# A change to a kernel

A Trainium2 kernel in Tile. Each change is traced through the code before it is run; then its result is given, and at the end why.

## The inputs

From the reference program:

~~~python
kernel_name = 'mk_seq_postln_d4_jaxref_r8_ac17f0'
~~~

The reference program's inputs, by name, type and shape:

~~~text
L0_attn_x: float32 [8, 256, 128]
L0_attn_ig_w: float32 [8, 16, 16]
L0_attn_ig_b: float32 [8, 16]
L0_attn_ag_w: float32 [8, 16, 16]
L0_attn_ag_b: float32 [8, 16]
L0_attn_a_param: float32 [128]
L0_ffn_wqkv: float32 [2, 128, 1536]
L0_ffn_q_scale: float32 [2, 64]
L0_ffn_k_scale: float32 [2, 64]
L0_ffn_wo: float32 [2, 512, 128]
L0_ffn_ln_g: float32 [2, 128]
L0_ffn_ln_b: float32 [2, 128]
L0_ffn_w1: float32 [2, 128, 682]
L0_ffn_b1: float32 [2, 682]
L0_ffn_w2: float32 [2, 341, 128]
L0_ffn_b2: float32 [2, 128]
L1_attn_W_in: float32 [128, 512]
L1_attn_conv_w: float32 [256, 1, 4]
L1_attn_conv_b: float32 [256]
L1_attn_W_xproj: float32 [256, 33]
L1_attn_w_dt: float32 [256]
L1_attn_b_dt: float32 [256]
L1_attn_A_log: float32 [256, 16]
L1_attn_D_param: float32 [256]
L1_attn_W_out: float32 [256, 128]
L1_ffn_w_router: float32 [128, 32]
L1_ffn_w_gate: float32 [32, 128, 128]
L1_ffn_w_up: float32 [32, 128, 128]
L1_ffn_w_down: float32 [32, 128, 128]
L2_attn_la_wqs: float32 [16, 128, 64]
L2_attn_la_wks: float32 [16, 128, 64]
L2_attn_la_wvs: float32 [16, 128, 64]
L2_attn_la_pw: float32 [1024, 128]
L2_attn_la_pb: float32 [128]
L2_attn_la_g: float32 [128]
L2_attn_la_b: float32 [128]
L2_attn_lf_w1: float32 [128, 512]
L2_attn_lf_b1: float32 [512]
L2_attn_lf_w2: float32 [512, 128]
L2_attn_lf_b2: float32 [128]
L2_attn_lf_g: float32 [128]
L2_attn_lf_b: float32 [128]
L2_attn_sa_wqs: float32 [16, 128, 64]
L2_attn_sa_wks: float32 [16, 128, 64]
L2_attn_sa_wvs: float32 [16, 128, 64]
L2_attn_sa_pw: float32 [1024, 128]
L2_attn_sa_pb: float32 [128]
L2_attn_sa_g: float32 [128]
L2_attn_sa_b: float32 [128]
L2_attn_pf_w1: float32 [128, 512]
L2_attn_pf_b1: float32 [512]
L2_attn_pf_w2: float32 [512, 128]
L2_attn_pf_b2: float32 [128]
L2_attn_pf_g: float32 [128]
L2_attn_pf_b: float32 [128]
L2_ffn_router_w: float32 [8, 128]
L2_ffn_rg: float32 [8, 128, 512]
L2_ffn_ru: float32 [8, 128, 512]
L2_ffn_rd: float32 [8, 512, 128]
L2_ffn_sg: float32 [128, 1024]
L2_ffn_su: float32 [128, 1024]
L2_ffn_sd: float32 [1024, 128]
L3_attn_w_qkv: float32 [128, 384]
L3_attn_w_o: float32 [128, 128]
L3_attn_log_xi: float32 [16]
L3_ffn_weight: float32 [128, 128]
L3_ffn_alpha: float32 [1]
L3_ffn_bias: float32 [128]
~~~

## The kernel

This version passes the check below. Parts that the changes do not touch are left out, as marked.

~~~python
from collections import deque
from contextlib import ExitStack, contextmanager
from itertools import chain
import numpy as np
import concourse.bass as bass
import concourse.tile as tile
from concourse import mybir
from concourse.masks import make_identity
from concourse._compat import with_exitstack
F32 = mybir.dt.float32
BF = mybir.dt.bfloat16
I32 = mybir.dt.int32
# ... lines 13 to 15 left out
PSUM = bass.MemoryType.PSUM
DRAM = bass.MemoryType.DRAM
P = 128
B = 8
S = 256
T = B * S
NT = T // P
EPS = 1e-5
NEG = -1.0e30
_V = {}
def _vcols():
    n = 0
    def add(name, k=1):
# ... lines 29 to 54 left out
    add("bias")
# ... lines 56 to 59 left out
def _tables():
    f = np.float32
    cols, n = [], 0
    def add(name, a):
        nonlocal n
        a = np.asarray(a, f)
        _C[name] = (n, n + a.shape[1])
        n += a.shape[1]
        cols.append(a)
# ... lines 69 to 79 left out
    tiles = lambda a: a.reshape(2, P, 64).transpose(1, 0, 2).reshape(P, P)
# ... lines 81 to 83 left out
    c3, s3 = np.cos(th), np.sin(th)
    cc, ss = np.ones((P, S), f), np.zeros((P, S), f)
    for h in range(16):
        if (h % 4) >> 1 & 1:
            for m in range(4):
                for odd in range(2):
                    cc[8 * h + 2 * m + odd] = c3[:, m]
                    ss[8 * h + 2 * m + odd] = s3[:, m] if odd else -s3[:, m]
    add("c3", cc)
    add("s3", ss)
# ... lines 94 to 101 left out
    def madd(name, a):
        nonlocal m
        a = np.asarray(a, f)
        _M[name] = (m, m + a.shape[1])
        m += a.shape[1]
        mcols.append(a)
# ... lines 108 to 118 left out
def _layout(d):
    d = {k: np.asarray(v) for k, v in d.items()}
    f = np.float32
    out = {}
    out["x"] = d["L0_attn_x"].reshape(T, P).T
    vec = np.zeros((P, _V["n"]), f)
    def put(name, a):
        a = np.asarray(a).reshape(-1)
# ... lines 127 to 139 left out
    put("convw", d["L1_attn_conv_w"].reshape(2, P, 4).transpose(0, 2, 1))
# ... lines 141 to 144 left out
    put("alog", d["L1_attn_A_log"].reshape(2, P, 16).transpose(0, 2, 1))
# ... lines 146 to 151 left out
    for r in range(3):
        vec[r::64, _V["lxi"] : _V["lxi"] + 4] = d["L3_attn_log_xi"].reshape(2, 8)[:, 1::2]
    put("alpha", np.repeat(d["L3_ffn_alpha"], P))
    put("bias", d["L3_ffn_bias"])
# ... lines 156 to 158 left out
    for h in range(8):
        r = slice(16 * h, 16 * h + 16)
        wg[r, 0, r] = d["L0_attn_ig_w"][h]
        wg[r, 1, r] = d["L0_attn_ag_w"][h]
    out["wg"] = wg.reshape(P, 2 * P)
    def chunks(w):
# ... lines 165 to 167 left out
        return a.reshape(k, P, -1).transpose(1, 0, 2).reshape(P, -1)
    scales = [d["L0_ffn_" + n] for n in ("q_scale", "k_scale")]
    out["qks"] = np.stack([a for s in scales for a in (s, np.roll(s, 32, 1))], 1).reshape(1, 512)
# ... lines 171 to 176 left out
    out["w1"] = np.concatenate(
        [d["L1_attn_W_in"], chunks(d["L1_attn_W_xproj"]), chunks(d["L1_attn_W_out"]), d["L1_ffn_w_router"], d["L2_ffn_router_w"].T], 1
    )
    for n in ("gate", "up", "down"):
        out[f"e1{n}"] = d[f"L1_ffn_w_{n}"]
    lay, ffn = [], []
    for a, m in (("la", "lf"), ("sa", "pf")):
        for n in ("wqs", "wks", "wvs"):
            lay.append(chunks(d[f"L2_attn_{a}_{n}"].transpose(0, 2, 1).reshape(1024, P)))
        lay.append(chunks(d[f"L2_attn_{a}_pw"]))
        ffn += [d[f"L2_attn_{m}_w1"], chunks(d[f"L2_attn_{m}_w2"])]
# ... lines 188 to 193 stand in the diff
    w = d["L3_attn_w_qkv"]
    pairs = w[:, :256].reshape(P, -1, 2)[:, :, ::-1].reshape(P, 256)
    out["w3"] = np.concatenate([w, pairs, d["L3_attn_w_o"], d["L3_ffn_weight"].T], 1)
    return {k: np.ascontiguousarray(v) for k, v in out.items()}
def interleave(gens, depth, lag, follow=None, follow_lag=0.0, extra=()):
    gens, live, t0 = list(gens), [], 0.0
    waiting, free, second = deque(), 0.0, [[0.0, g] for g in extra]
    while gens or live or second or waiting:
        while gens and len(live) < depth:
            live.append([t0, gens.pop(0)])
            t0 += lag
        while waiting and len(second) < 2:
            t, value = waiting.popleft()
            second.append([max(t, free), follow(value)])
# ... lines 208 to 211 left out
        except StopIteration as end:
# ... lines 213 to 217 left out
            if follow:
                waiting.append((t0, end.value))
def on_pe(gens, depth, extra=()):
    gens, live, free = list(gens), [[0.0, g] for g in extra], 0.0
    depth += len(live)
    while gens or live:
        while gens and len(live) < depth:
            live.append([free, gens.pop(0)])
# ... lines 226 to 234 left out
class _Kernel:
    def __init__(self, ctx, tc, ins, out):
        self.tc, self.nc, self.ins, self.out = tc, tc.nc, ins, out
# ... lines 238 to 240 left out
        self.right = lambda name, scope=ctx, bufs=1: scope.enter_context(
            tc.tile_pool(reuse_waits="tile", name=name, bufs=bufs, side="right")
# ... lines 243 to 245 left out
        self.dram = pool("dram", space=DRAM)
# ... lines 247 to 250 left out
        n = ins["w0"].shape[1] // 2
        self.w0 = self.right("w0", self.scope).tile([P, 2, n], F32, name="w_local")
        self.x = self.xs.tile([P, T], F32, tag="x", name="x_in")
        nc.sync.dma_start(self.x, ins["x"])
# ... lines 255 to 257 left out
        self.one = const.tile([P, 1], F32, name="one")
        nc.gpsimd.memset(self.one, 1.0)
        self.wg = const.tile([P, 2, P], F32, name="wg")
        nc.sync.dma_start(self.wg, ins["wg"].rearrange("p (a b) -> p a b", a=2))
        self.vec = const.tile([P, _V["n"]], F32, name="vec")
        nc.sync.dma_start(self.vec, ins["vec"])
        self.rot = const.tile([P, 512], F32, name="rot_table")
        nc.sync.dma_start(self.rot, ins["cst"][:, slice(*_C["rot"])])
        r = slice(_C["iota32"][0], _C["n"])
        self.rt = const.tile([P, r.stop - r.start], F32, name="route_tables")
        nc.sync.dma_start(self.rt, ins["cst"][:, r])
        self.msk = const.tile([P, _M["n"]], BF, name="msk")
        nc.gpsimd.dma_start(self.msk, ins["msk"])
        self.ident = const.tile([P, P], F32, name="ident")
        make_identity(nc, self.ident)
        self.centre = const.tile([P, P], F32, name="centre")
        nc.vector.tensor_scalar(self.centre, self.ident, -1.0 / P, None, ALU.add)
        self.identb = const.tile([P, P], BF, name="identb")
        nc.vector.tensor_copy(self.identb, self.ident)
# ... lines 277 to 287 left out
        self.gate2 = const.tile([P, 2, NT], F32, name="gate2")
# ... lines 289 to 291 left out
        for l in range(2):
            nc.sync.dma_start(self.w0[:, l, :], ins["w0"][:, l * n : (l + 1) * n])
        self.w1 = const.tile([P, ins["w1"].shape[1]], F32, name="w1")
        nc.sync.dma_start(self.w1, ins["w1"])
        self.places = [self.dram.tile([2560, P], F32, name=f"places{i}") for i in range(2)]
        self.scatters = [], []
    def v(self, name, j=0, n=1):
        c = _V[name] + j
        return self.vec[:, c : c + n]
# ... lines 301 to 308 left out
    def banks(self, **tags):
        with self.tc.tile_pool(reuse_waits="tile", name="ps", bufs=1, space=PSUM) as self.ps:
            self.tags = tags
            yield
    def psum(self, tag="M", name="ps", n=512):
        return self.ps.tile([P, n], F32, tag=tag, name=name, bufs=self.tags[tag])
    def mm(self, out, lhsT, rhs, start=True, stop=True):
        return self.nc.tensor.matmul(out, lhsT, rhs, start=start, stop=stop)
    def issue_after(self, later, earlier):
        for i in later:
            self.tc.add_manual_dep(
                i.ins,
                earlier.ins.name,
                mybir.DependencyInfo(mybir.DependencyClass.NoSync, mybir.DependencyReason.DATA),
                reason="issue order",
            )
    def wait_for(self, later, earlier):
        self.tc.add_manual_dep(
            later.ins,
            earlier.ins.name,
            mybir.DependencyInfo(mybir.DependencyClass.Sync, mybir.DependencyReason.DATA),
            reason="rows of one tensor",
        )
    def exp_ln(self, last=None):
        i = self.nc.scalar.preload_act_table_set("natural_log_exp_and_others")
        if last is not None:
            self.issue_after([i], last)
        self.tc.keep_in_program_order(i)
        return i
    def layernorm(self, *args, **kw):
        for _ in self.layernorm_steps(*args, **kw):
            pass
    def layernorm_steps(self, pool, src, dst, eps=EPS, tag="ln", steps=False):
        nc = self.nc
        n = src.shape[-1]
        if not steps and n <= S:
            ps = self.psum(name="ln")
            xc, var = ps[:, 0:n], ps[:, S : S + n]
            self.mm(xc, self.centre, src)
            sq = pool.tile([P, n], F32, tag=tag + "sq", name="ln_sq", bufs=2)
            nc.scalar.activation(sq, xc, AF.Square)
            self.mm(var, self.mean, sq)
            rs = pool.tile([P, n], F32, tag=tag + "rs", name="ln_rs", bufs=2)
            nc.scalar.activation(rs, var, AF.Ln, bias=eps)
            nc.scalar.activation(rs, rs, AF.Exp, scale=-0.5)
            nc.vector.tensor_mul(dst, xc, rs)
            return
        mean = self.psum(name="ln_mean")[:, :n]
        self.mm(mean, self.mean, src)
        xc = pool.tile([P, n], F32, tag=tag + "xc", name="ln_xc")
        nc.vector.tensor_sub(xc, src, mean)
        sq = pool.tile([P, n], F32, tag=tag + "sq", name="ln_sq")
        nc.scalar.activation(sq, xc, AF.Square)
        yield
        var = self.psum(name="ln_var")[:, :n]
        self.mm(var, self.mean, sq)
        rs = pool.tile([P, n], F32, tag=tag + "rs", name="ln_rs")
        nc.scalar.activation(rs, var, AF.Ln, bias=eps)
# ... lines 367 to 372 stand in the diff
        nc.vector.tensor_reduce(nm, sc, AX.X, ALU.max, negate=True)
        e = work.tile([P, groups, keys], F32, tag=tag, name="e")
        sm = small.tile([P, groups], F32, tag="sm", name="sm")
        for g in range(groups):
            nc.scalar.activation(e[:, g, :], sc[:, g, :], AF.Exp, bias=nm[:, g : g + 1], accum_out=sm[:, g : g + 1])
        rc = small.tile([P, groups], F32, tag="rc", name="rc")
        nc.vector.reciprocal(rc, sm)
        return e, rc
    def transposed(self, work, src, tag="pt"):
        pt = self.psum("B", "pt")
        for j in range(4):
            self.last = self.nc.tensor.transpose(pt[:, j * P : (j + 1) * P], src[:, j * P : (j + 1) * P], self.ident)
# ... lines 385 to 387 left out
    def rglru(self):
        nc, tc = self.nc, self.tc
        self.y = self.xs.tile([P, T], F32, tag="x", name="x_rglru")
        with tc.tile_pool(reuse_waits="tile", name="l0", bufs=1) as w, tc.tile_pool(reuse_waits="tile", name="l0t", bufs=2) as wk:
# ... lines 392 to 396 left out
            self.cleared = [
                nc.sync.dma_start(p.rearrange("(p g a) d -> p g (a d)", g=5, p=P), zero.unsqueeze(1).to_broadcast([P, 5, 512]))
# ... lines 399 to 403 left out
    def rglru_group(self, b0, tiles, work):
        nc = self.nc
        cols = slice(b0 * S, (b0 + 4) * S)
# ... lines 407 to 409 left out
        gx, ga, sh, pp = tiles
        flat = lambda a: a.rearrange("p b s -> p (b s)")
        nc.gpsimd.memset(sh[:, :, 0:1], 1.0)
        for i in range(2):
            bs = slice(2 * i, 2 * i + 2)
            for k, (dst, bias) in enumerate(((gx, "igb"), (ga, "agb"))):
                ps = self.psum("M", "gate")
                self.mm(ps, self.wg[:, k, :], flat(x[:, bs]))
                last = nc.scalar.activation(flat(dst[:, bs]), ps, AF.Sigmoid, bias=self.v(bias))
# ... lines 419 to 421 left out
        nc.scalar.activation(sh[:, :, 1:S], ga[:, :, 0 : S - 1], AF.Exp, scale=c1)
        nc.scalar.activation(ga, ga, AF.Exp, scale=c2)
        for b in range(4):
            nc.vector.tensor_tensor_scan(pp[:, b], sh[:, b], self.zero.to_broadcast([P, S]), 1.0, ALU.mult, ALU.add)
# ... lines 426 to 428 left out
        nc.scalar.activation(ga, ga, AF.Ln)
        nc.scalar.activation(ga, ga, AF.Exp, scale=0.5)
# ... lines 431 to 435 left out
        for b in range(4):
            nc.vector.tensor_tensor_scan(ga[:, b], self.one.to_broadcast([P, S]), gx[:, b], 0.0, ALU.mult, ALU.add)
# ... lines 438 to 443 left out
    def softplus(self, pool, src, n, tag, scale=1.0, bias=0.0):
        nc = self.nc
        e = pool.tile([P, n], F32, tag=tag + "e", name="sp_e")
        nc.scalar.activation(e, src, AF.Abs, scale=scale, bias=bias)
        nc.scalar.activation(e, e, AF.Exp, scale=-1.0)
        l = pool.tile([P, n], F32, tag=tag + "l", name="sp_l")
        nc.scalar.activation(l, e, AF.Ln, bias=1.0)
# ... lines 451 to 454 left out
        nc.scalar.activation(t, src, AF.Relu, scale=scale, bias=bias)
        nc.vector.tensor_add(l, l, t)
        return l
    def shift(self, dst, src):
        nc = self.nc
        nc.gpsimd.tensor_copy(dst[0:64, :], src[0:64, :])
        nc.gpsimd.memset(dst[64:P, 0:1], 0.0)
        nc.scalar.copy(dst[64:P, 1:S], src[64:P, 0 : S - 1])
    def local_qk(self, l, h, w, rot, work, local, small, pools):
        nc = self.nc
        ss = small.tile([P, 4, 8], F32, tag="ss", name="ss")
        rn = small.tile([P, 4, 8], F32, tag="rn", name="rn")
        ts = []
        for n in range(2):
            for t in range(2):
# ... lines 470 to 473 left out
                nc.vector.tensor_reduce(ss[:, 2 * n + t, :], sq, AX.X, ALU.add)
                t1 = local.tile([P, 8, 64], F32, tag="t1", name="t1", bufs=3)
                t2 = local.tile([P, 8, 2, 32], F32, tag="t2", name="t2", bufs=3)
                table = lambda k: rot[:, l, 2 * n + k, t, :].unsqueeze(1).to_broadcast([P, 8, 64])
# ... lines 478 to 480 left out
                ts.append((t1, t2.rearrange("p h a d -> p h (a d)")))
                yield 2.0
            r = slice(2 * n, 2 * n + 2)
            nc.gpsimd.tensor_scalar(ss[:, r], ss[:, r], 1e-24, None, ALU.max)
            nc.scalar.activation(rn[:, r], ss[:, r], AF.Ln, scale=65536.0)
            nc.scalar.activation(rn[:, r], rn[:, r], AF.Exp, scale=-0.5)
            dst = pools.tile([P, 4, S], F32, tag="qk"[n], name="qk"[n])
            for t in range(2):
                t1, t2 = ts.pop(0)
# ... lines 490 to 492 left out
                if n:
                    nc.gpsimd.tensor_tensor(t1, t1, rn[:, 2 + t, :].unsqueeze(2).to_broadcast([P, 8, 64]), ALU.mult)
                for c in range(4):
                    cols = slice(c * P, (c + 1) * P)
                    nc.tensor.transpose(ps[:, cols], f1[:, cols], self.ident)
                nc.scalar.copy(dst[:, :, t * P : (t + 1) * P], ps.rearrange("p (c t) -> p c t", c=4))
            if n:
                k = dst
            else:
                q = dst
            yield 1.5
        return q, k, rn
    def local_attention(self, l, h, w, rot, work, local, small, pools):
        nc = self.nc
        q, k, rn = yield from self.local_qk(l, h, w, rot, work, local, small, pools)
        v = pools.tile([P, 3, 512], F32, tag="v", name="v")
        for a in range(3):
            ps = self.psum("Q", "vps")
            self.mm(ps, h[:, 64 * a : 64 * a + P], w[:, l, 1024:1536])
            nc.scalar.copy(v[:, a, :], ps)
        yield 1.5
        ot = pools.tile([P, 4, S], F32, tag="ot", name="ot")
        parts = (((0, P, 0, 0),), ((128, 64, 64, 1), (192, 64, 128, 2)))
        for t in range(2):
            mask = self.m("band")[:, t * P : (t + 1) * P].unsqueeze(1).to_broadcast([P, 4, P])
# ... lines 518 to 520 left out
            for g in range(4):
                for q0, n, k0, _ in parts[t]:
                    for j in range(2):
                        r = slice(64 * j, 64 * j + 64)
# ... lines 525 to 532 left out
            for j in range(2):
                for g in range(4):
                    nc.scalar.activation(
                        e[:, j, g, :], scs[:, j, g, :], AF.Exp, bias=nm[:, j, g : g + 1], scale=rq[:, j, g : g + 1], accum_out=sm[:, j, g : g + 1]
# ... lines 537 to 539 left out
            nc.gpsimd.tensor_tensor(e, e, rc.unsqueeze(3).to_broadcast([P, 2, 4, P]), ALU.mult)
            yield 4.0
            pts = [self.transposed(local, e[:, j].rearrange("p g k -> p (g k)")) for j in range(2)]
            o = self.psum("M", "o").rearrange("p (c t) -> p c t", c=4)
            for g in range(4):
                for q0, n, _, a in parts[t]:
                    qs = slice(q0 - t * P, q0 - t * P + n)
# ... lines 547 to 549 left out
            nc.scalar.copy(ot[:, :, t * P : (t + 1) * P], o)
            yield 3.0
        return ot
    def local_block(self, l, x, w, rot, work, local, small, pools):
        nc = self.nc
        wo = w[:, l, 1536:2048].rearrange("p (c f) -> p c f", c=4)
# ... lines 556 to 560 left out
        ot = yield from self.local_attention(l, h, w, rot, work, local, small, pools)
        ps = self.psum("M", "wo")
        for c in range(4):
            self.mm(ps[:, 0:S], wo[:, c, :], ot[:, c, :], c == 0, c == 3)
# ... lines 565 to 573 left out
        gs = [self.psum("M", "g") for _ in range(2)]
# ... lines 575 to 577 left out
        with self.tc.high_priority():
            for c in range(3):
                last = nc.scalar.activation(ge[0 : size(c), c, :], part(c), AF.Gelu, bias=self.v(f"b1g{l}", c)[0 : size(c), :])
# ... lines 581 to 584 left out
        ps = self.psum("M", "a")
# ... lines 586 to 591 left out
        ps = self.psum("M", "w2")
# ... lines 593 to 599 left out
    def mamba_sequence(self, b, x, y, na, das, work, scan):
# ... lines 601 to 604 left out
        flat = lambda a: a.rearrange("p c s -> p (c s)")
        tile = lambda name, bufs=1: work.tile([P, 2, S], F32, tag="ma_" + name, name=name, bufs=bufs)
        ps = self.psum("M", "xin").rearrange("p (c s) -> p c s", c=2)
# ... lines 608 to 610 left out
        for c in range(2):
            nc.scalar.activation(xc[:, c, :], ps[:, c, :], AF.Identity, scale=self.v("convw", 4 * c + 3), bias=self.v("convb", c))
# ... lines 613 to 617 left out
        ps = self.psum("M", "z")
# ... lines 619 to 621 left out
        nc.scalar.activation(flat(sz), ps, AF.Silu)
        self.exp_ln(nc.scalar.activation(xc, xc, AF.Silu))
        yield 2.0
        ps = self.psum("M", "xps")
# ... lines 626 to 628 left out
        nc.scalar.copy(xs, ps[0:33, 0:S])
        xd = self.dram.tile([33, S], F32, name=f"xs{b}")
        nc.sync.dma_start(xd, xs)
        def rows(m):
            bc = scan.tile([P, 2, 2, S], F32, tag="bc", name="bc", bufs=3)
            for k in range(2):
                r = 1 + 16 * k + 2 * m
                src = xd[r : r + 2, :].rearrange("n s -> (n s)").unsqueeze(0).to_broadcast([P, 2 * S])
                nc.sync.dma_start(bc[:, k].rearrange("p n s -> p (n s)"), src)
            return bc
        raw = self.psum("M", "raw")[:, 0:S]
        self.mm(raw, self.ident[0:33, 0:1].to_broadcast([33, P]), xs)
# ... lines 641 to 645 left out
        nc.scalar.activation(e, e, AF.Exp, scale=-1.0)
        nc.scalar.activation(d, e, AF.Ln, bias=1.0)
# ... lines 648 to 677 left out
        ps = self.psum("M", "wout")[:, 0:S]
# ... lines 679 to 690 left out
        ps = self.psum("M", "lg")[:, 0 : 2 * n]
# ... lines 692 to 694 left out
    def local_mamba(self):
        nc, tc = self.nc, self.tc
        w = self.w0
        with (
            tc.tile_pool(reuse_waits="tile", name="ma1", bufs=1) as one,
            tc.tile_pool(reuse_waits="tile", name="ma", bufs=2) as work,
            tc.tile_pool(reuse_waits="tile", name="mas", bufs=6) as small,
            tc.tile_pool(reuse_waits="tile", name="map", bufs=2) as scan,
        ):
# ... lines 704 to 735 left out
            tiles.append(scan.tile([P, 4, S], F32, tag="bc", name="rg", bufs=3))
# ... lines 737 to 746 left out
            def then(value):
# ... lines 748 to 752 left out
                steps = self.mamba_sequence(b, z, self.x, na, das, work, scan)
# ... lines 754 to 805 left out
    def route1(self, t0, t1, pools, small):
# ... lines 807 to 829 left out
        rows = self.y_next.rearrange("p (t d) -> p t d", d=P)
# ... lines 831 to 865 left out
    def route2(self, b, z, work, small):
        nc = self.nc
        E, CAP = 8, 320
        ts = slice(2 * b, 2 * b + 2)
# ... lines 870 to 872 left out
        rs = four[:, 6, 0]
        nc.scalar.activation(rs, self.ssq[:, ts], AF.Ln, scale=1.0 / P, bias=float(np.finfo(np.float32).eps))
        nc.scalar.activation(rs, rs, AF.Exp, scale=-0.5)
# ... lines 876 to 939 left out
    def rows_of(self, pool, k):
        nc = self.nc
        bt = pool.tile([P, 2560], F32, name="bt")
        got = [pool.tile([P, 4, P], F32, name=f"got{g}") for g in range(5)]
# ... lines 944 to 953 left out
    def gather(self, pool, buf, get, t, tag, bufs=None):
        r = pool.tile([P, P], F32, tag=tag, name="got", **({"bufs": bufs} if bufs else {}))
# ... lines 956 to 962 left out
    def weights1(self, pool, g):
        w = pool.tile([P, 3, 4, P], F32, tag="w", name="w_moe1")
        for k, n in enumerate(("gate", "up", "down")):
            self.nc.sync.dma_start(w[:, k], self.ins[f"e1{n}"][4 * g : 4 * g + 4].rearrange("e h f -> h e f"))
        return w
    def moe1(self):
        nc, tc = self.nc, self.tc
        E, CAP = 32, 80
        with (
            tc.tile_pool(reuse_waits="tile", name="m1", bufs=1) as one,
            tc.tile_pool(reuse_waits="tile", name="m1w", bufs=3) as work,
        ):
            full = one.tile([96, 4 * P], F32, name="bias_full")
            nc.sync.dma_start(full, self.ins["b2"])
            bt, group = self.rows_of(one, 0)
            self.cst = self.fw.tile([P, _C["iota32"][0] - 512], F32, name="cst")
            nc.sync.dma_start(self.cst, self.ins["cst"][:, 512 : _C["iota32"][0]])
            self.w3 = self.fw.tile([P, self.ins["w3"].shape[1]], F32, name="w3")
            nc.sync.dma_start(self.w3, self.ins["w3"])
            groups = 0
            ybuf = self.ybuf1 = self.dram.tile([E * CAP, P], F32, name="ybuf1")
            yv = ybuf.rearrange("(e c) d -> c e d", c=CAP)
            for g in range(E // 4):
# ... lines 986 to 989 left out
                if g == 2:
                    self.bias_rows(one, full)
                pg, pu = self.psum("A", "pg"), self.psum("A", "pu")
                for k, pp in enumerate((pg, pu)):
# ... lines 994 to 997 left out
                nc.scalar.activation(sg, pg[:, : 4 * CAP], AF.Silu)
# ... lines 999 to 1007 left out
    def raw_weights(self, pool, i):
        w = pool.tile([P, 2048], F32, tag="w", name="w_attn")
        self.nc.sync.dma_start(w, self.ins["w2"][:, 2048 * i : 2048 * (i + 1)])
        return w
    def fold(self, name, pool, then=None):
# ... lines 1013 to 1017 left out
        for which in range(2):
            if which:
                if then:
                    self.raw.append(then())
# ... lines 1022 to 1024 left out
            for r in range(2):
                banks = self.psum("A", "fold", 1024).rearrange("p (j f) -> p j f", j=2)
                for c in range(4):
                    for j in range(2):
                        rows = slice(64 * j, 64 * j + 64)
                        self.mm(banks[:, j, c * P : (c + 1) * P], lhs[rows, 4 * r + c, :], rhs[rows, 4 * r + c, :])
                for j in range(2):
# ... lines 1032 to 1034 left out
                    else:
                        nc.scalar.copy(vp[:, :, g, :], banks[:, j].rearrange("p (a b) -> p a b", a=4))
                yield
        ps = self.psum("B", "less")
# ... lines 1039 to 1041 left out
        nc.vector.tensor_sub(res, self.ident, ps[:, :P])
        return kq, vp, res
    def bias_rows(self, pool, full):
        nc = self.nc
        self.bias = self.fc.tile([96, 4, P], BF, name="bias_rows")
        flat = self.bias.rearrange("p i d -> p (i d)")
        part = pool.tile([96, 4 * P], BF, name="bias_part")
        for i in range(3):
            r = slice(32 * i, 32 * i + 32)
            self.issue_after([nc.vector.tensor_copy(part, full)], self.placed)
            self.issue_after([nc.gpsimd.tensor_copy(flat[r], part[r])], self.scatters[0][-1])
            if i < 2:
                nc.vector.tensor_sub(full, full, part)
    def add_bias(self, out, i):
        self.mm(out[:, 0:2, :], self.onesb[0:96, :], self.bias[:, i : i + 1, :].to_broadcast([96, 2, P]), True, False)
    def normed(self, ps, work, small, tag):
        nc = self.nc
        st = small.tile([P, 2, 6], F32, tag="st", name="st")
        mv = small.tile([P, 2, 2], F32, tag="mv", name="mv")
        for t in range(2):
            nc.vector.bn_stats(st[:, t, :], ps[:, t, :])
            nc.vector.bn_aggr(mv[:, t, :], st[:, t, :])
        rs = small.tile([P, 2], F32, tag="rs", name="rs")
        nc.scalar.activation(rs, mv[:, :, 1], AF.Ln, bias=EPS)
        nc.scalar.activation(rs, rs, AF.Exp, scale=-0.5)
        z = work.tile([P, 2, P], F32, tag=tag, name="z")
        for t in range(2):
            nc.vector.tensor_scalar(z[:, t, :], ps[:, t, :], mv[:, t, 0:1], rs[:, t : t + 1], ALU.subtract, ALU.mult)
        return z
    def by_channel(self, z):
        zt = self.psum("B", "zt")
        for t in range(2):
            self.nc.tensor.transpose(zt[:, t * P : (t + 1) * P], z[:, t, :], self.ident)
        return zt[:, :S]
    def mha(self, x, fw, mask, bias, work, small, pools):
# ... lines 1077 to 1079 left out
        for g in range(4):
            k = pools.tile([P, 4, S], F32, tag="kp", name="kp", bufs=8)
            for i in range(2):
# ... lines 1083 to 1085 left out
                nc.scalar.copy(k[:, 2 * i : 2 * i + 2, :].rearrange("p a b -> p (a b)"), ps)
            kp.append(k)
            yield 1.8, 0.0
        cols = [[slice(P * t + 32 * c, P * t + 32 * c + 32) for c in range(4)] for t in range(2)]
        rows = [slice(32 * c, 32 * c + 32) for c in range(4)]
        es = []
        for t in range(2):
            sc = self.psum("A", "sc")
            sc3 = sc.rearrange("p (h k) -> p h k", h=16)
            if mask is not None:
                for c in range(4):
                    self.mm(sc3[rows[c]], self.identb[:, rows[c]], mask.unsqueeze(1).to_broadcast([P, 16, 32]), True, False)
            for g in range(4):
                for c in range(4):
                    first = mask is None and g == 0
                    self.mm(sc3[rows[c], 4 * g : 4 * g + 4, :], x[:, cols[t][c]], kp[g][:, :, cols[t][c]], first, g == 3)
# ... lines 1102 to 1104 left out
            nc.vector.tensor_tensor(e, sc3, nm.unsqueeze(2).to_broadcast([P, 16, 32]), ALU.subtract)
            nc.scalar.activation(e, e, AF.Exp)
# ... lines 1107 to 1110 left out
            nc.gpsimd.tensor_tensor(e, e, rc.unsqueeze(2).to_broadcast([P, 16, 32]), ALU.mult)
            es.append(e)
            yield 1.3, 0.0
        vs = []
        for t in range(2):
            v = pools.tile([P, 4, 4, P], F32, tag="vs", name="vs", bufs=3)
            for c in range(4):
                ps = self.psum("K", "vps")
                for j in range(4):
                    self.mm(ps[rows[j], :], x[:, cols[t][c]], vp[:, j, :, :])
                copy = nc.scalar.copy if c % 2 else nc.vector.tensor_copy
                copy(v[:, c, :, :].rearrange("p a b -> p (a b)"), ps)
            vs.append(v)
            yield 3.6, 0.5
        out = self.psum("M", "out").rearrange("p (t d) -> p t d", t=4)
        self.add_bias(out, bias)
        for t in range(2):
            pt = self.transposed(work, es[t].rearrange("p g k -> p (g k)"))
            for g in range(4):
                for c in range(4):
                    self.mm(out[rows[c], t, :], pt[:, g, rows[c]], vs[t][:, c, g, :], False, False)
            for c in range(4):
                self.mm(out[rows[c], t, :], x[:, cols[t][c]], res, False, t == 1)
# ... lines 1134 to 1136 left out
    def ffn(self, x, w, name, bias, work, small):
# ... lines 1138 to 1141 left out
        for i in range(2):
            ps = self.psum("K", "hps")
            for j in range(2):
                c = 2 * i + j
                self.mm(ps[:, j * S : (j + 1) * S], w1[:, c * P : (c + 1) * P], x)
                nc.scalar.activation(h[:, c, :], ps[:, j * S : (j + 1) * S], AF.Relu, bias=self.v(name + "_b1", c))
        yield 1.8, 1.0
        out = self.psum("M", "out").rearrange("p (t d) -> p t d", t=4)
        self.add_bias(out, bias)
        for t in range(2):
            ts = slice(t * P, (t + 1) * P)
            for c in range(4):
                self.mm(out[:, t, :], h[:, c, ts], w2[:, c, :], False, False)
            self.mm(out[:, t, :], x[:, ts], self.ident, False, t == 1)
# ... lines 1156 to 1158 left out
    def chunked(self):
# ... lines 1160 to 1164 left out
        there = lambda src, dst: (cp(src), pc(dst))
        with (
            tc.tile_pool(reuse_waits="tile", name="ch", bufs=3) as work,
            tc.tile_pool(reuse_waits="tile", name="chs", bufs=6) as small,
            tc.tile_pool(reuse_waits="tile", name="chp", bufs=2) as pools,
            tc.tile_pool(reuse_waits="tile", name="prep", bufs=1) as prep,
        ):
            def affine(z, name, tag, view=None):
                zt = self.by_channel(z)
                x = work.tile([P, S], F32, tag=tag, name="x_" + name)
                src, dst = view(zt, x) if view else (zt, x)
                nc.vector.tensor_scalar(dst, src, self.v(name + "_g"), self.v(name + "_b"), ALU.mult, ALU.add)
                return x
            got = []
            def results(b):
                got.extend(self.gather(work, self.ybuf1, self.get1, 2 * b + j, "got", 6) for j in range(2))
            for b in range(3):
                results(b)
            def combined(b):
                ps = self.psum("B", "back")
                for j in range(2):
                    t = 2 * b + j
                    r = got[t]
                    nc.vector.tensor_scalar(r, r, self.gate1[:, t : t + 1], None, ALU.mult)
                    nc.tensor.transpose(ps[:, j * P : (j + 1) * P], r, self.ident)
                if b + 3 < B:
                    assert len(got) == 2 * b + 6
                    results(b + 3)
                s = work.tile([P, S], F32, tag="xc", name="xc", bufs=1)
                self.combined = nc.vector.scalar_tensor_tensor(s, self.x[:, bass.ts(b, S)], 2.0, ps[:, 0:S], ALU.mult, ALU.add)
# ... lines 1195 to 1200 left out
            def one_sequence(b):
                cs = bass.ts(b, S)
                if b not in ready:
                    yield 0.0, 6.0 * b
                    ready[b] = yield from combined(b)
                xb = ready.pop(b)
                z = yield from self.mha(xb, self.fws[0], None, 0, work, small, pools)
                if b == B - 1:
                    self.weights_shared()
                nc.scalar.activation(xb, xb, AF.Identity, bias=self.v("pf_b"))
                x1 = affine(z, "la", "x1")
                yield 0.3, 0.6
                z = yield from self.ffn(x1, w[:, 0, :], "lf", 1, work, small)
                x2 = affine(z, "lf", "x2", there)
                yield 0.3, 0.6
                z = yield from self.mha(x2, self.fws[1], self.m("blk8"), 2, work, small, pools)
                x3 = affine(z, "sa", "x1")
                yield 0.3, 0.6
                if b + 3 < B:
                    ready[b + 3] = yield from combined(b + 3)
                z = yield from self.ffn(x3, w[:, 1, :], "pf", 3, work, small)
                zt = self.by_channel(z)
                x4 = work.tile([P, S], F32, tag="x2", name="x_pf")
                nc.vector.scalar_tensor_tensor(cp(x4), pc(zt), self.v("pf_g"), cp(xb), ALU.mult, ALU.add)
                yield 0.3, 0.6
                out = self.psum("M", "out").rearrange("p (t d) -> p t d", t=4)
                for t in range(2):
                    nc.tensor.transpose(out[:, t, :], x4[:, t * P : (t + 1) * P], self.ident)
                z = self.normed(out[:, 0:2, :], work, small, "z")
                yield 0.3, 2.5
                for t in range(2):
                    sq = work.tile([P, P], F32, tag="xsq", name="xsq", bufs=1)
                    nc.scalar.activation(sq, z[:, t, :], AF.Square, accum_out=self.ssq[:, 2 * b + t : 2 * b + t + 1])
# ... lines 1234 to 1239 stand in the diff
                yield 0.3, 1.0
                if b < B - 1:
                    yield from self.rest
# ... lines 1243 to 1248 stand in the diff
    def weights2(self, e):
        nc = self.nc
        w = self.wmoe.tile([P, 3, 512], F32, tag="w", name="w_moe2")
        nc.sync.dma_start(w[:, 0, :], self.ins["e2rg"][e])
        nc.sync.dma_start(w[:, 1, :], self.ins["e2ru"][e])
        nc.sync.dma_start(w[:, 2, :].rearrange("p (c h) -> p c h", c=4), self.ins["e2rd"][e].rearrange("(c p) h -> p c h", p=P))
        return w
    def weights_shared(self):
        nc = self.nc
        gu = self.fw.tile([P, 2, 1024], F32, tag="la_kq", name="w_shared")
        nc.sync.dma_start(gu[:, 0, :], self.ins["e2sg"])
        nc.sync.dma_start(gu[:, 1, :], self.ins["e2su"])
        down = self.fw.tile([P, 1024], F32, tag="la_vp", name="w_shared")
        nc.sync.dma_start(down.rearrange("p (c h) -> p c h", c=8), self.ins["e2sd"].rearrange("(c p) h -> p c h", p=P))
        self.wsh = gu, down
    def moe2(self):
# ... lines 1265 to 1267 left out
        y = self.xs.tile([P, T], F32, tag="x", name="x_moe2")
        ws = self.ws
        gu, down = self.wsh
        keep = self.pool("keep")
        self.typed_start()
        with (
            tc.tile_pool(reuse_waits="tile", name="m2", bufs=1) as one,
            tc.tile_pool(reuse_waits="tile", name="m2w", bufs=2) as work,
        ):
            ss = []
# ... lines 1278 to 1299 stand in the diff
                next(common)
            for _ in self.rest:
                pass
            bt, group = self.rows_of(one, 1)
            for _ in common:
                pass
            ybuf = self.dram.tile([E * CAP, P], F32, name="ybuf2")
            groups = 0
            for e in range(E):
                w = ws.pop(0) if ws else self.weights2(e)
                while 512 * groups < CAP * (e + 1):
# ... lines 1311 to 1314 left out
                for c in range(4):
                    pg, pu = self.psum("A", "pg"), self.psum("A", "pu")
                    self.mm(pg[:, :CAP], w[:, 0, c * P : (c + 1) * P], xe)
                    self.mm(pu[:, :CAP], w[:, 1, c * P : (c + 1) * P], xe)
                    nc.scalar.activation(h[:, c, :], pg[:, :CAP], AF.Silu)
                    nc.vector.tensor_mul(h[:, c, :], h[:, c, :], pu[:, :CAP])
                ys = work.tile([P, 3, P], F32, tag="ys", name="ys")
                py = self.psum(name="py")
                for i, n in enumerate((P, P, CAP - 2 * P)):
                    for c in range(4):
                        self.mm(py[0:n, i * P : (i + 1) * P], h[:, c, i * P : i * P + n], w[:, 2, c * P : (c + 1) * P], c == 0, c == 3)
                nc.any.tensor_copy(ys[:, 0:2, :].rearrange("p a b -> p (a b)"), py[:, 0 : 2 * P])
                nc.any.tensor_copy(ys[0:64, 2, :], py[0:64, 2 * P : 3 * P])
                r0 = e * CAP
                nc.sync.dma_start(ybuf[r0 : r0 + 2 * P, :].rearrange("(a p) d -> p a d", p=P), ys[:, 0:2, :])
# ... lines 1330 to 1350 stand in the diff
            first = chain(results(0, self.ty), self.typed_before(0))
            for i in (2, 3):
                for _ in shared(i):
                    next(first, None)
            for _ in first:
                pass
            self.exp_ln(self.silu)
    def ternary_weights(self, pool, out):
        nc = self.nc
        wt = self.w3[:, 768:896]
        ab = pool.tile([P, 1], F32, name="ab")
        nc.vector.tensor_reduce(ab, wt, AX.X, ALU.add, apply_absolute_value=True)
        ps = self.psum()
# ... lines 1364 to 1370 left out
        we = out.tile([P, P], F32, name="we")
        nc.vector.tensor_scalar(we, wt, th, self.v("alpha"), ALU.is_gt, ALU.mult)
        nc.vector.tensor_sub(we, we, lo)
        return we
    def typed_weights(self, pool):
# ... lines 1376 to 1378 left out
        self.we = self.ternary_weights(pool, self.fw)
        ix = pool.tile([P, 4], F32, name="ix")
        i = nc.scalar.activation(ix, self.v("lxi", 0, 4), AF.Exp, scale=-1.0)
        self.issue_after([i], self.exp_ln_load)
        self.decay = self.fw.tile([P, 4, S], BF, name="decay")
        rows = self.c("row3")
        for h in range(2):
            decay = self.decay[:, 2 * h : 2 * h + 2, :]
            full = self.rot.rearrange("p (i s) -> p i s", i=2)
            for i in range(2):
                i = nc.vector.tensor_scalar(full[:, i, :], self.c("place"), ix[:, 2 * h + i : 2 * h + i + 1], None, ALU.mult)
                self.issue_after([i], self.combined)
            part = pool.tile([P, 2, S], BF, tag="part", name="decay_part")
            for i in range(3):
# ... lines 1393 to 1395 left out
                if i == 0:
                    nc.vector.tensor_scalar(decay, part, rows[:, 0:1], None, ALU.mult)
                else:
                    nc.vector.scalar_tensor_tensor(decay, part, rows[:, i : i + 1], decay, ALU.mult, ALU.add)
    def typed_inputs(self, xb, vm, work):
        nc = self.nc
        rot = []
        for n in range(2):
            ps = self.psum("M", "proj")
            self.mm(ps[:, 0:S], self.w3[:, n * P : (n + 1) * P], xb)
            self.mm(ps[:, S:512], self.w3[:, 384 + n * P : 384 + (n + 1) * P], xb)
# ... lines 1407 to 1409 left out
            nc.vector.tensor_mul(t2, ps[:, S:512], self.c("s3"))
            nc.gpsimd.tensor_add(t1, t1, t2)
            rot.append(t1)
# ... lines 1413 to 1415 left out
        for i in (0, 4):
            shp = [P, 4, S]
            nc.gpsimd.tensor_tensor(
                km[:, i : i + 4, :], k.unsqueeze(1).to_broadcast(shp), self.c("sel8")[:, i : i + 4].unsqueeze(2).to_broadcast(shp), ALU.mult
            )
        yield
        ps = self.psum("M", "v")
        for t in range(2):
            self.mm(ps[:, t * P : (t + 1) * P], xb[:, t * P : (t + 1) * P], self.w3[:, 256:384])
# ... lines 1425 to 1430 left out
    def typed_scores(self, unit, q, km, decay, last):
        t, r0, r1 = unit
        keys, nr = P * (t + 1), r1 - r0
        sc = self.psum("A", "sc", 1024).rearrange("p (j r k) -> p j r k", j=2, r=nr)
        half = [slice(64 * j, 64 * j + 64) for j in range(2)]
        line = [self.mm(sc[:, j], q[h, t * P : (t + 1) * P], km[h, r0:r1, 0:keys], True, False) for j, h in enumerate(half)]
        for j, h in enumerate(half):
            line.append(self.mm(sc[:, j, 1::2, :], self.onesb[h, :], decay[h, r0 // 2 : r1 // 2, 0:keys], False, False))
        for j in range(2):
            line.append(self.mm(sc[:, j, :, keys - P : keys], self.identb, self.m("causal").unsqueeze(1).to_broadcast([P, nr, P]), False, True))
        for i in line:
            if last is not None:
                self.issue_after([i], last)
            last = i
        return sc, last
    def typed_softmax(self, unit, sc, work, small):
        nc = self.nc
        t, r0, r1 = unit
        keys, n = P * (t + 1), 2 * (r1 - r0)
# ... lines 1450 to 1454 left out
        for i in reversed(range(n)):
            nc.scalar.activation(e[:, i, :], sc[:, i, :], AF.Exp, bias=nm[:, i : i + 1], accum_out=sm[:, i : i + 1])
        rc = small.tile([P, n], F32, tag="rc", name="rc")
        self.paced = nc.vector.reciprocal(rc, sm)
        nc.gpsimd.tensor_tensor(e, e, rc.unsqueeze(2).to_broadcast([P, n, keys]), ALU.mult)
# ... lines 1460 to 1463 left out
    def typed_outputs(self, unit, pts, vm, o, last):
        t, r0, r1 = unit
        for i in range(4):
            r, kt = r0 + i // (t + 1), i % (t + 1)
            for j, pt in enumerate(pts):
                m = self.mm(
                    o[64 * j : 64 * j + 64, t * P : (t + 1) * P],
                    vm[:, kt, r * P + 64 * j : r * P + 64 * j + 64],
                    pt[:, i, :],
                    r == 0 and kt == 0,
                    r == 7 and kt == t,
                )
                if last is not None:
                    self.issue_after([m], last)
    def typed_start(self):
        one, self.ty, self.tys = self.pool("ty1"), self.pool("ty", 2), self.pool("tys", 6)
        self.vms, self.inputs = [], {}
        for i in range(2):
# ... lines 1482 to 1487 stand in the diff
        nc, work, small = self.nc, self.ty, self.tys
        we, decay, inputs, before = self.we, self.decay, self.inputs, self.typed_before
        def after(b, o):
            cs = bass.ts(b, S)
# ... lines 1492 to 1510 stand in the diff
        scs, es, o = {}, {}, None
        for i in range(n + 3):
            last = pts = None
            if i >= 3:
                pts = self.typed_transposed(es.pop(i - 3), work)
                last = self.last
            if i < n:
                b, u = units[i]
                while b not in inputs:
                    if next(side[0], True):
# ... lines 1521 to 1527 left out
            if i >= 3:
                b, u = units[i - 3]
                if u[:2] == (0, 0):
                    o = self.psum("O", "o")[:, 0:S]
                    if b + 2 < B:
                        side.append(self.results(b + 2, work))
                self.typed_outputs(u, pts, inputs[b][2], o, last)
                if u[:2] == (1, 6):
                    rest = after(b, o)
                    next(rest)
                    if b + 2 < B:
                        side.append(before(b + 2))
                    side.append(rest)
# ... lines 1541 to 1545 left out
BANKS = {"local_mamba": dict(Q=2, A=1, B=1, M=2, Y=1), "chunked": dict(K=3, A=2, B=1, M=2), "moe2": dict(A=2, B=2, M=3, S=1), "typed": dict(A=2, B=2, O=1, M=1)}
STAGES = ("rglru", "local_mamba", "moe1", "chunked", "moe2", "typed")
@with_exitstack
def kernel_body(ctx: ExitStack, tc: tile.TileContext, ins, out, stages=STAGES):
    k = _Kernel(ctx, tc, ins, out)
    for s in stages:
        with k.banks(**BANKS.get(s, dict(A=2, B=2, M=4))):
            getattr(k, s)()
def kernel(**inputs):
    import concourse.bacc as _bacc
    from concourse.bass_utils import run_bass_kernel_spmd as _run
    nc = _bacc.Bacc("TRN2", target_bir_lowering=False, num_devices=1)
    arrays = {f"in_{n}_dram": a for n, a in _layout(inputs).items()}
    ins = {
        n[3:-5]: nc.dram_tensor(n, a.shape, mybir.dt.from_np(a.dtype), kind="ExternalInput").ap() for n, a in arrays.items()
    }
    out = nc.dram_tensor("out_0_dram", (P, T), F32, kind="ExternalOutput").ap()
    with tile.TileContext(nc) as tc:
        kernel_body(tc, ins, out)
    r = _run(nc, [arrays], core_ids=[0])
    return np.ascontiguousarray(np.asarray(r.results[0]["out_0_dram"]).T).reshape(B, S, P)
~~~

## The check

Each version is built for the chip and then run in the instruction-level simulator with its race detector on. The run must end, and the outputs must be finite and agree with the reference within bounds. A version can fail by a data race, a semaphore race, a deadlock, NaN or inf, wrong values, a read of memory that it has not written, or a refusal by the build. The simulator fills memory that was never written with NaN and refuses most reads of bytes that still belong to an earlier tile. Tile gives a tile its slot at its first write; tiles of one tag take their slots in the order in which the code first writes them, while other ready work may be reordered; a deadlock over slots is found when the kernel is built. The race detector takes semaphore waits and drains, with what follows from them, as order. Queue order serves between TensorE's matmuls and transposes, except in the row-tile case below; on another engine it does not order a compute instruction's write after an earlier compute instruction's read, whatever the distance. It also counts as data races, when nothing orders them, two engines on one PSUM bank and 32-partition quadrant, reads included; two matmuls from different row tiles of one tiling mode into one bank and quadrant; and two Pool instructions in which different Q7 cores both read or both write the same 16 partitions, the cores being counted from each operand's start partition. A wait on an engine's compute instruction covers its earlier compute instructions. Most reads of SBUF or PSUM bytes last written under another tensor's name are refused, padding included.

## Change 1, to the kernel above

~~~diff
--- before.py
+++ after.py
@@ -188,6 +188,7 @@
     rows = np.zeros((96, 4, P), f)
     rows[::32] = np.stack([d["L2_attn_" + n] for n in ("la_pb", "lf_b2", "sa_pb", "pf_b2")])
     out["b2"] = rows.reshape(96, 4 * P)
+    out["rows"] = np.asarray(d["L3_ffn_bias"], f).reshape(1, P)
     out["w2"], out["wf"] = np.concatenate(lay, 1), np.concatenate(ffn, 1)
     for n in ("rg", "ru", "rd", "sg", "su", "sd"):
         out["e2" + n] = d["L2_ffn_" + n]
@@ -367,6 +368,24 @@
         self.norm = nc.scalar.activation(rs, rs, AF.Exp, scale=-0.5)
         yield
         nc.vector.tensor_mul(dst, xc, rs)
+    def token_norm(self, src, dst, small):
+        nc = self.nc
+        st = small.tile([P, 2, 6], F32, tag="st", name="st")
+        mv = small.tile([P, 2, 2], F32, tag="mv", name="mv")
+        for t in range(2):
+            nc.vector.bn_stats(st[:, t, :], src[:, t, :])
+            nc.vector.bn_aggr(mv[:, t, :], st[:, t, :])
+        rs = small.tile([P, 2], F32, tag="rs", name="rs")
+        nc.scalar.activation(rs, mv[:, :, 1], AF.Ln, bias=EPS)
+        self.norm = nc.scalar.activation(rs, rs, AF.Exp, scale=-0.5)
+        yield
+        for t in range(2):
+            nc.vector.tensor_scalar(dst[:, t, :], src[:, t, :], mv[:, t, 0:1], rs[:, t : t + 1], ALU.subtract, ALU.mult)
+    def channels(self, z, dst, copy):
+        ps = self.psum("M", "zt")
+        for t in range(2):
+            self.nc.tensor.transpose(ps[:, t * P : (t + 1) * P], z[:, t, :], self.ident)
+        copy(dst, ps[:, 0:S])
     def softmax(self, small, work, sc, groups, keys, tag):
         nc = self.nc
         nm = small.tile([P, groups], F32, tag="nm", name="nm")
@@ -1234,6 +1253,7 @@
                 nc.any.tensor_copy(y[:, cs], self.by_channel(z))
                 yield 0.3, 0.8
                 self.logits(b, y, self.w1[:, 866:874], self.lg2[:, 2 * b : 2 * b + 2, :])
+                nc.sync.dma_start(self.zrows[b * S : (b + 1) * S, :].rearrange("(t p) d -> p t d", p=P), z)
                 assert self.routed == b
                 self.routed = b + 1
                 self.rest = self.route2(b, z, work, small)
@@ -1243,6 +1263,7 @@
                 else:
                     next(self.rest)
             self.routed = 0
+            self.zrows = self.dram.tile([T, P], F32, name="rows_chunked")
             on_pe([one_sequence(b) for b in range(B)], 3, [self.typed_weights(prep)])
         self.chunk_scope.close()
         self.x = y
@@ -1278,22 +1299,25 @@
             def shared(i):
                 cs = bass.ts(i, 512)
                 acc = self.psum("S", "acc")
+                s = keep.tile([P, 4, P], F32, name="s")
+                nc.sync.dma_start(s, self.zrows[512 * i : 512 * (i + 1), :].rearrange("(t p) d -> p t d", p=P))
+                ss.append(s)
                 for c in range(8):
                     pg, pu = self.psum("A", "pg"), self.psum("A", "pu")
                     self.mm(pg, gu[:, 0, c * P : (c + 1) * P], x[:, cs])
                     self.mm(pu, gu[:, 1, c * P : (c + 1) * P], x[:, cs])
                     h = work.tile([P, 512], F32, tag="sh", name="sh")
-                    i = nc.scalar.activation(h, pg, AF.Silu)
+                    self.silu = nc.scalar.activation(h, pg, AF.Silu)
                     if self.norm:
-                        self.issue_after([i], self.norm)
+                        self.issue_after([self.silu], self.norm)
                         self.norm = None
-                    self.silu = i
                     self.paced = nc.vector.tensor_mul(h, h, pu)
-                    self.mm(acc, down[:, c * P : (c + 1) * P], h, c == 0, c == 7)
+                    for t in range(4):
+                        ts = slice(t * P, (t + 1) * P)
+                        self.mm(acc[:, ts], h[:, ts], down[:, c * P : (c + 1) * P], c == 0 and t == 0, c == 7 and t == 3)
                     yield
-                s = keep.tile([P, 512], F32, name=f"s{i}")
-                nc.vector.tensor_add(s, acc, x[:, cs])
-                ss.append(s)
+                s = s.rearrange("p t d -> p (t d)")
+                nc.vector.tensor_add(s, acc, s)
             self.norm = None
             common = shared(0)
             for _ in range(2):
@@ -1330,21 +1354,20 @@
                 nc.sync.dma_start(ybuf[r0 + 2 * P : r0 + CAP, :], ys[0:64, 2, :])
             got = [[self.gather(keep, ybuf, self.get2[:, k], t, f"got{k}{t}") for k in range(2)] for t in range(NT)]
             def results(b, work):
-                ps = self.psum("M", "back")
+                z = self.rows(b)
                 for j in range(2):
                     t = 2 * b + j
-                    r1, r2 = got[t]
-                    i = nc.vector.tensor_scalar(r1, r1, self.gate2[:, 0, t : t + 1], None, ALU.mult)
-                    self.issue_after([i], self.paced)
-                    nc.vector.scalar_tensor_tensor(r1, r2, self.gate2[:, 1, t : t + 1], r1, ALU.mult, ALU.add)
-                    nc.tensor.transpose(ps[:, j * P : (j + 1) * P], r1, self.ident)
-                s = work.tile([P, S], F32, tag="s", name="s")
-                nc.vector.tensor_add(s, ss[b // 2][:, b % 2 * S : (b % 2 + 1) * S], ps[:, 0:S])
+                    for k in range(2):
+                        i = nc.vector.scalar_tensor_tensor(z[:, j, :], got[t][k], self.gate2[:, k, t : t + 1], z[:, j, :], ALU.mult, ALU.add)
+                        if k == 0:
+                            self.issue_after([i], self.paced)
                 yield
                 if b == 0:
                     self.exp_ln(self.silu)
-                yield from self.layernorm_steps(work, s, y[:, bass.ts(b, S)], steps=True)
+                yield from self.token_norm(z, z, self.tys)
+                self.channels(z, y[:, bass.ts(b, S)], nc.vector.tensor_copy)
             self.results = results
+            self.rows = lambda b: ss[b // 2][:, b % 2 * 2 : b % 2 * 2 + 2, :]
             for _ in shared(1):
                 pass
             self.x = y
@@ -1482,6 +1505,8 @@
             vm = one.tile([P, 2, 8 * 136], F32, name=f"vm{i}")
             self.nc.gpsimd.memset(vm, 0.0)
             self.vms.append(vm)
+        self.bias3 = one.tile([P, P], F32, name="bias3")
+        self.nc.sync.dma_start(self.bias3, self.ins["rows"].to_broadcast([P, P]))
     def typed_before(self, b):
         self.inputs[b] = yield from self.typed_inputs(self.x[:, bass.ts(b, S)], self.vms[b % 2], self.ty)
     def typed(self):
@@ -1492,19 +1517,31 @@
             ot = work.tile([P, S], F32, tag="ot", name="ot")
             nc.scalar.copy(ot, o)
             yield
-            ps = self.psum("M", "wo")
-            self.mm(ps[:, 0:S], self.w3[:, 640:768], ot)
-            s = work.tile([P, S], F32, tag="s", name="s")
-            nc.vector.tensor_add(s, ps[:, 0:S], self.x[:, cs])
+            ps = self.psum("M", "wo")[:, 0:S]
+            for t in range(2):
+                ts = slice(t * P, (t + 1) * P)
+                self.mm(ps[:, ts], ot[:, ts], self.w3[:, 640:768], t == 0, t == 1)
+            s = work.tile([P, 2, P], F32, tag="s", name="s")
+            flat = lambda a: a.rearrange("p t d -> p (t d)")
+            nc.vector.tensor_add(flat(s), ps, flat(self.rows(b)))
             yield
-            yield from self.layernorm_steps(work, s, s, steps=True)
-            ps = self.psum("M", "lin")
-            self.mm(ps[:, 0:S], we, s)
-            s2 = work.tile([P, S], F32, tag="s2", name="s2")
-            nc.vector.scalar_tensor_tensor(s2, ps[:, 0:S], self.v("bias"), s, ALU.add, ALU.add)
+            yield from self.token_norm(s, s, small)
+            st = work.tile([P, S], F32, tag="st", name="s_t")
+            self.channels(s, st, nc.scalar.copy)
+            nc.gpsimd.tensor_tensor(s, s, self.bias3.unsqueeze(1).to_broadcast([P, 2, P]), ALU.add)
             yield
-            yield from self.layernorm_steps(work, s2, s2, steps=True)
-            nc.sync.dma_start(self.out[:, cs], s2)
+            ps = self.psum("M", "lin")[:, 0:S]
+            for t in range(2):
+                ts = slice(t * P, (t + 1) * P)
+                self.mm(ps[:, ts], st[:, ts], we, t == 0, t == 1)
+            s2 = work.tile([P, 2, P], F32, tag="s2", name="s2")
+            nc.vector.tensor_add(flat(s2), ps, flat(s))
+            yield
+            yield from self.token_norm(s2, s2, small)
+            s3 = work.tile([P, S], F32, tag="s3", name="s3")
+            self.channels(s2, s3, nc.scalar.copy)
+            yield
+            nc.sync.dma_start(self.out[:, cs], s3)
         units = [(b, u) for b in range(B) for u in [(0, 0, 4), (0, 4, 8)] + [(1, r, r + 2) for r in range(0, 8, 2)]]
         n = len(units)
         side = deque([chain(self.results(1, work), before(1))])
~~~

### Trace

1. Hunks in order.
- `_layout`: new input `rows` [1,128], the L3 ffn bias.
- `token_norm` and `channels` are new. They use small-pool tags "st", "mv", "rs" and PSUM tag "M".
- `chunked`: DRAM tile `zrows` [2048,128], one store of `z` per sequence.
- `shared(i)`: `s` becomes [128,4,128], named "s" instead of `f"s{i}"`, allocated at the start and loaded from `zrows`. `acc` (tag S) is written token-major by four matmuls per c.
- `results`: works in place on `self.rows(b)`, a view of `ss[b // 2]`, then `token_norm` and `channels` into `y`.
- `typed_start`: `bias3` [128,128] by broadcast DMA.
- `after`: token-major `wo` and `lin`, residual from `self.rows(b)`, new tags "st" and "s3" in `ty`.

2. `rows` and `bias3`. The load is a float32 to float32 DMA on `nc.sync` whose source repeats one 512-byte row over 128 partitions. The Trainium skill, page "DMA: Bandwidth & Descriptors", allows a repeated source and forbids only a repeated destination. All of `bias3` is written, and its one reader is the GpSimd add in `after`, with SBUF operands only. Both ends are legal.

3. `zrows`: is it defined and written before use? `self.zrows = self.dram.tile(...)` stands before `on_pe(...)`, and generator bodies run only inside `on_pe`. Sequence b writes rows 256b to 256b+255 as `(t p) d -> p t d`, matching `z` [128,2,128]: b=0 writes rows 0–255, b=4 rows 1024–1279, b=7 rows 1792–2047. `shared(i)` reads rows 512i to 512i+511, so i=0 reads sequences 0 and 1 and i=3 reads 6 and 7. All eight stores are traced in `chunked`, before `moe2`, on a pool tile. `y` is `by_channel(z)`, so `zrows` is the same data as `x`, token-major.

4. `acc` flags. For c=0, t=0, start is true: columns 0–127 are written and the bits of the whole bank are cleared on all four quadrants, since the output has 128 partitions. For c=0, t=1..3, start is false and the bits are clear. The Trainium skill, page "PSUM — Partial Sum Buffer", states that such a matmul overwrites, and names this idiom for groups on disjoint columns. For c=1..7 the bits are set and each matmul adds. Tag S has its own bank, so no other start lands there. The product is `h[:, ts].T @ down_c`, [token, channel], which matches the layout of `s`. The same page states that matmuls complete in program order. The t=1..3 matmuls share no bytes with t=0; their place after it rests on Tile's same-bank tracking giving queue order between TensorE instructions. No fault on these lines.

5. The tag of `s`. Before: `keep.tile([P, 512], F32, name=f"s{i}")`, four names. After: `keep.tile([P, 4, P], F32, name="s")`, no tag, no `bufs`. The default tag follows the name, so the four tiles share one tag and its slots. The rename goes together with the removal of `i = nc.scalar.activation(...)`, which used to overwrite `i` and made the old names distinct in any case. How many slots does the tag have? `keep = self.pool("keep")` passes no count, while `self.pool("ty", 2)` and `self.pool("tys", 6)` do, and `one` is made by `self.pool("ty1")`. The definition of `pool` is left out; the printed sibling `self.right` has `bufs=1`, and the calls that ask for 2 explicitly point to a default of 1.

6. Lifetimes of the four tiles.
- ss[0]: written in `shared(0)`; read by `results(0)`, `results(1)`, `after(0)`, `after(1)`.
- ss[1]: written in `shared(1)`; read for b=2,3.
- ss[2], ss[3]: written in `shared(2)`, `shared(3)`; read for b=4..7.
`after(b)` and `results(b + 2)` are traced in `typed`, after all four `shared` calls. In traced order all four tiles are needed at once: four slots of 2 KiB per partition.

7. Does one slot close a cycle? ss[0] takes the slot at its DMA. The DMA into ss[1] waits for the release of ss[0], which needs `nc.vector.tensor_add(flat(s), ps, flat(self.rows(b)))` in `after(1)`. Reordering alone might allow that, so the chain is followed back.
- `after(1)` reads `ps = self.psum("M", "wo")` from the PSUM pool of stage `typed`.
- `moe2` holds A=2, B=2, M=3, S=1, which is 8 banks. `typed` holds A=2 tiles of 1024 columns (4 banks), B=2, O=1, M=1, also 8 banks. `typed` can have banks only as the `moe2` tiles give them up.
- `acc` of `shared(1)` is released only after `nc.vector.tensor_add(s, acc, s)`, which reads ss[1]. With S=1, `acc` of `shared(2)` waits for that add, its `h` tiles (tag "sh", bufs=2) fill after c=0,1, and its `pg`/`pu` then stay held on both A banks.
- So banks S and A of `moe2` are never freed until ss[1] is written, and `after(1)` needs scores, transposes and outputs across the `typed` pool.
- `self.exp_ln(self.silu)` at the end of `moe2` is issued after the last Silu of `shared(3)`. That Silu sits behind the stalled `shared(2)`.
The cycle is: ss[1] DMA waits for `after(1)`, which waits for the end of `shared(3)`, which waits for the add of `shared(1)`, which waits for the ss[1] DMA.

8. Would more slots remove it? With 2 or 3 the stall moves to ss[2] or ss[3]: the add that frees `acc` still waits for a slot that ss[0] holds until `after(1)`. Only four slots hold all tiles, and no printed line asks for four.

9. `results`. `self.rows(b)` gives t 0:2 for even b and 2:4 for odd b. The sum is x + shared + gate0·r1 + gate1·r2, as before. `token_norm` normalises over the 128 free channels with `bn_stats`, in place; `mv` and `rs` are float32 pointer scalars starting at partition 0. After it, the view holds the normalised rows, equal to `self.x[:, cs]` transposed, which is the residual that `after` needs. The values agree.

10. `after`. `wo` and `lin` use start at t=0 only, so t=1 overwrites on clear bits, as in step 4. `st` is copied from the transposes of `s` before the bias is added, so `lin` sees the normalised input and `s2 = lin + s + bias`. With M=1 in `typed`, each PSUM tile is written and read with no `yield` between: `wo` then its add, `zt` then its copy, `lin` then its add. Tag "st" in `ty` and "st" in `tys` belong to different pools. Each VectorE instruction has at most one PSUM input. The new SBUF tiles take a few KiB; the total cannot be formed from the printed lines.

11. Weighing. Steps 2–4, 9 and 10 close. Steps 5–8 show four tiles that are needed together under one tag with too few slots, a cycle that exists on every schedule. A deadlock over slots is found at build time, so it comes before any run-time fault. The remaining doubt is the unprinted buffer count of `keep`. The forecast is a deadlock reported by the build.

Verdict before the run: it deadlocks (chance of passing: 7 in 100).

### Result

The version deadlocked.

~~~text
DeadlockException: Deadlock detected!
Tile s_12123 (needed by I-12124, InstDMACopy from kernel.py::1303) is waiting for a slot of tag 's' (without tag= or offset=, a tile's tag is its name) of pool 'keep' (bufs=1); all of that tag's slots are held by s_11464.
Tile acc_12214 (needed by I-12224, InstMatmult from kernel.py::317) is waiting for a slot of tag 'S' of pool 'ps' (bufs=1); all of that tag's slots are held by acc_12122.
Tile sh_12257 (needed by I-12258, InstActivation from kernel.py::1310) is waiting for a slot of tag 'sh' (without tag= or offset=, a tile's tag is its name) of pool 'm2w' (bufs=2); all of that tag's slots are held by sh_12221, sh_12236.
Tile pg_12278 (needed by I-12280, InstMatmult from kernel.py::317) is waiting for a slot of tag 'A' of pool 'ps' (bufs=2); all of that tag's slots are held by pg_12253, pu_12254.
If the tiles on a line above must be live at the same time, raise bufs= for their tag or give some of them another tag.
  line 1600, in kernel: with tile.TileContext(nc) as tc:
~~~

## Trying a fix

Steps 5 to 8 found this fault. The message confirms `bufs=1` for pool 'keep': `s_11464` holds tag 's' while `s_12123` waits, and `acc_12122`, two `sh` tiles and `pg_12253`, `pu_12254` back up. Each `shared(i)` needs its own tag, as `f"s{i}"` gave.

~~~diff
--- before.py
+++ after.py
@@ -1300,5 +1300,5 @@
                 cs = bass.ts(i, 512)
                 acc = self.psum("S", "acc")
-                s = keep.tile([P, 4, P], F32, name="s")
+                s = keep.tile([P, 4, P], F32, name=f"s{i}")
                 nc.sync.dma_start(s, self.zrows[512 * i : 512 * (i + 1), :].rearrange("(t p) d -> p t d", p=P))
                 ss.append(s)
~~~

In `shared`, `i` now stays the integer argument, since the Silu goes to `self.silu`, so the names are s0 to s3 and each has its own slot. The four tiles take 8 KiB per partition, as the four tiles of the passing kernel did. What remains is the SBUF total with the new tags `st`, `s3` and `bias3`, or a fault that the deadlock hid: a cycle over the single `M` bank in `typed`. Chance of passing: 77 in 100.

The patched version passed the check.

The run confirms that four tags clear the deadlock and that the `st`, `s3`, `bias3` and `M` risks did not materialise; the patched version was not run on a chip. The patch cures the fault for the check, adds no order and gives up no part of the change. Keeping the name and giving that `keep.tile` call `bufs=4` would be another place to mend; that was not run.

## Why change 1 failed

A tile without `tag=` or `offset=` takes its name as its tag, and all tiles of that tag share its `bufs`; the message states both. Tiles that must live together therefore need as many slots, or distinct tags.

Before the change, the name carried `i`, which the loop had rebound to the Silu instruction. How the instruction reads as text in a name is not printed; that the names were distinct is inferred from the pass of that kernel. The patched name carries the call index.

On a chip. The build stops while the instructions are being ordered, so no program exists and nothing reaches a chip.

The trace in hindsight. Steps 5 and 7 decided it, and both hold: the shared tag, and the chain from the ss[1] load back through the banks, whose first links are the waits in the message. Step 5 inferred one slot from printed calls, with the definition of `pool` left out; the message settles that doubt, which step 11 had kept open. Step 8, on two slots, was not run, and the closing links of step 7 into `typed` are not named in the message. The patched version keeps the lines of steps 2–4, 9 and 10 and passes the check, which also settles the SBUF total that step 10 could not form.

To carry over. When a change renames a tile allocated in a repeatedly called function, or drops the index from its name, count the tiles that now share the tag against the pool's `bufs`. Find the last use of each; if it depends on work that needs a later tile of the tag, both tiles need slots at once. A last use that is merely traced later does not prove this, since other ready work may be reordered.
